# A change to a kernel

A Trainium2 kernel in Tile for eight cores. Each change is traced through the code before it is run; then its result is given, and at the end why.

## The inputs

From the reference program:

~~~python
kernel_name = 'mk_audio_tower_d1_tok_audfeat512_r4_3d3e04'
~~~

The reference program's inputs, by name, type and shape, before any split over the cores:

~~~text
x: bfloat16 [32, 375, 128]
L0_tok_W: bfloat16 [128, 640]
L0_tok_b: bfloat16 [128]
L0_tok_gamma: bfloat16 [128]
L0_tok_beta: bfloat16 [128]
L0_attn_Wqkv: bfloat16 [128, 384]
L0_attn_bqkv: bfloat16 [384]
L0_attn_Wout: bfloat16 [128, 128]
L0_attn_bout: bfloat16 [128]
L0_attn_ln_gamma: bfloat16 [128]
L0_attn_ln_beta: bfloat16 [128]
L0_attn_decay_logits: bfloat16 [8]
L0_ffn_gate_w: bfloat16 [8, 128]
L0_ffn_w1: bfloat16 [8, 128, 128]
L0_ffn_b1: bfloat16 [8, 128]
L0_ffn_w2: bfloat16 [8, 128, 128]
L0_ffn_b2: bfloat16 [8, 128]
L0_ffn_sw1: bfloat16 [128, 128]
L0_ffn_sb1: bfloat16 [128]
L0_ffn_sw2: bfloat16 [128, 128]
L0_ffn_sb2: bfloat16 [128]
~~~

## The kernel

This version passes the check below. Parts that the changes do not touch are left out, as marked.

~~~python
import random
from concourse import mybir
import concourse.bass as bass
from concourse.libnrt import PhysicalAddress, get_dma_mask_from_physical, logical_to_physical_core_id
F32 = mybir.dt.float32
BF = mybir.dt.bfloat16
AF = mybir.ActivationFunctionType
OP = mybir.AluOpType
AX = mybir.AxisListType
ET = mybir.EngineType
NB = 4
T = 371
TP = 384
EPS = 1e-5
def input_shard_spec():
    return {"x": (("core_a", "core_b", "hbm"), None, None)}
class Graph:
    NBANK = 7
    TICK = 3413.0
    def __init__(self):
        self.ops = []
# ... lines 22 to 25 left out
    def op(self, eng, dur, fn, r=(), w=(), ps=(), lat=0, bias=0, alt=(), cols=None, after=()):
        i = len(self.ops)
        deps = set(after)
        for s in tuple(r) + tuple(ps):
            deps.update(self.writers.get(s, ()))
        for s in tuple(w):
            deps.update(self.writers.get(s, ()))
            deps.update(self.readers.get(s, ()))
        for s in r:
            self.readers.setdefault(s, set()).add(i)
        for s in tuple(w) + (tuple(ps) if eng == "PE" else ()):
            self.writers.setdefault(s, set()).add(i)
        for s in ps:
            self.psrefs.setdefault(s, set()).add(i)
        ch = [(eng, dur, fn)] + list(alt)
        self.ops.append(dict(lab=f"{w}{ps}", ch=ch, deps=sorted(deps), ps=tuple(ps), lat=lat, bias=bias, after=after,
                             cols=dur * 1.2 if cols is None else cols))
        return i
    @staticmethod
    def hop(a, b):
        if a == b:
            return 0 if a == "PE" else 130
        if a == "PE":
            return 200
# ... lines 50 to 56 stand in the diff
        for i, o in enumerate(self.ops):
            for d in o["deps"]:
                succ[d].append(i)
        cp = [0.0] * n
        for i in range(n - 1, -1, -1):
# ... lines 62 to 68 stand in the diff
        free = {}
        banks = [0.0] * self.NBANK
        psleft = {s: len(v) for s, v in self.psrefs.items()}
        held = {}
        order, bankof = [], {}
        ticks = {}
        arrive = [None] * n
        while ready:
# ... lines 77 to 80 left out
            for i in ready:
                o = self.ops[i]
                need = [s for s in o["ps"] if s not in held]
                if need and mfree is None:
                    continue
                bt = None
                for c, (eng, dur, fn) in enumerate(o["ch"]):
                    t = free.get(eng, 0.0)
                    for d in o["deps"]:
                        e, de, lat = done[d]
# ... lines 91 to 115 stand in the diff
                ticks[k] = ticks.get(k, 0) + o["cols"]
            for s in o["ps"]:
                if s not in held:
                    k = min((k for k in range(self.NBANK) if k not in taken), key=lambda k: banks[k])
                    held[s] = k
                    taken.add(k)
                    bankof[s] = k
            end = t + dur
            free[eng] = end
            done[i] = (end, eng, o["lat"])
            for s in o["ps"]:
                psleft[s] -= 1
# ... lines 128 to 152 stand in the diff
    out = outs[0]
    V, S, G, P = nc.vector, nc.scalar, nc.gpsimd, nc.tensor
    x = ins["x"]
    g = Graph()
    op = g.op
    with (
        tc.sbuf_pool(name="const", bufs=1) as cp,
        tc.psum_pool(name="ps", bufs=1) as pp,
        tc.tile_pool(name="dr", bufs=1, space=bass.MemoryType.DRAM) as dr,
    ):
        S.preload_act_table_set("natural_log_exp_and_others")
        banks = [pp.tile([128, 512], F32, name=f"bank{k}") for k in range(8)]
        fz = cp.tile([128, 256], BF, name="fz")
        def ps(sym, p, shape, dt=F32):
            ap = banks[g.bank[sym]][:]
            if dt is BF:
                ap = ap.bitcast(BF)
            n = 1
            for d in shape:
                n *= d
            ap = ap[0:p, 0:n]
            if len(shape) == 2:
                ap = ap.rearrange("p (a b) -> p a b", b=shape[1])
            elif len(shape) == 3:
                ap = ap.rearrange("p (a b c) -> p a b c", b=shape[1], c=shape[2])
            return ap
        def sb(name, shape, dt=BF):
            return cp.tile(shape, dt, name=name)
# ... lines 181 to 185 left out
        vecs = sb("vecs", [32, 128])
        wqkv_raw = sb("wqkv_raw", [128, 384])
        wout_raw = sb("wout_raw", [128, 128])
        bvrow = sb("bvrow", [128, 128])
        gam3 = sb("gam3", [128, 128])
        dec_bc = sb("dec_bc", [128, 8])
        w1 = sb("w1", [128, 9, 128])
        w2 = sb("w2", [128, 9, 128])
        b2 = sb("b2", [128, 128])
        ident = sb("ident", [128, 128])
# ... lines 196 to 198 left out
        cmat = sb("cmat", [128, 128])
        bmask = sb("bmask", [128, 8, 17])
        emask = sb("emask", [128, 2], F32)
        sel = sb("sel", [128, 3, 128])
        selg = sb("selg", [128, 3, 128])
        sel9 = sb("sel9", [128, 8, 128])
        tix = sb("tix", [128, 3, 8], F32)
        lbase = sb("lbase", [128, 8], F32)
        lnb = sb("lnb", [128, 8], F32)
        lt0 = sb("lt0", [128, 3, 8], F32)
        LT = sb("LT", [128, 3, 8], F32)
        epst = sb("epst", [128, 3, 8], F32)
        LTb = sb("LTb", [128, 3, 8, 16])
        WT = sb("WT", [128, 5, 128])
        colA = sb("colA", [128, 4], F32)
        cols = sb("cols", [128, 32], F32)
        colk = sb("colk", [128, 1], F32)
# ... lines 216 to 219 left out
        wq = sb("wq", [128, 384])
        rs_ = sb("rs_", [128, 1], F32)
        wz = sb("wz", [128, 128])
        colb = sb("colb", [128, 10])
        gateT = sb("gateT", [128, 8])
        boc = sb("boc", [128, 1], F32)
        w1c = sb("w1c", [128, 9, 128])
        allst = sb("allst", [128, 8, 24], F32)
# ... lines 228 to 230 left out
        ad = sb("ad", [128, 3], F32)
        xv = x[:, :, :].rearrange("b (p j) f -> p b j f", j=3)
        xi = []
        def dma(q, eng, o, i, r=(), w=(), lat=2200, bias=0):
            k = op(q, 400, lambda: eng.dma_start(out=o, in_=i), r=r, w=w, lat=lat, bias=bias,
                   after=() if bias or q != "SP" else tuple(xi))
            if bias and q == "SP":
                xi.append(k)
        with tc.collective(replica_groups=[list(range(8))], shared_outs=[allst[:], land[:]], sems=1 + NB) as cc:
# ... lines 240 to 248 left out
            VS = []
            def vload(a, b, src):
                VS.append(f"vecs{a}")
                dma("SP", nc.sync, vecs[a:b, :], src, r=["vecs"], w=[f"vecs{a}"])
            vload(3, 5, ins["L0_attn_bqkv"][0:256].rearrange("(o c) -> o c", o=2))
            vload(23, 24, row("L0_attn_ln_beta"))
            dma("SP", nc.sync, wqkv_raw[:], ins["L0_attn_Wqkv"][:, :], w=["wqkvr"])
            vload(22, 23, row("L0_attn_bout"))
            vload(14, 22, ins["L0_ffn_gate_w"][:, :])
            dma("SP", nc.sync, bvrow[0:1, :], ins["L0_attn_bqkv"][256:384].rearrange("(o c) -> o c", o=1), r=["bvz"], w=["bvrow"])
            dma("SP", nc.sync, wout_raw[:], ins["L0_attn_Wout"][:, :], w=["woutr"])
            vload(5, 6, row("L0_ffn_sb1"))
            vload(6, 14, ins["L0_ffn_b1"][:, :])
            dma("SP", nc.sync, w1[:, 0:8], ins["L0_ffn_w1"][:, :, :].rearrange("e h f -> h e f"), w=["w1"], lat=4000)
            dma("SP", nc.sync, w1[:, 8], ins["L0_ffn_sw1"][:, :], w=["w1s"])
            dma("SP", nc.sync, w2[:, 0:8], ins["L0_ffn_w2"][:, :, :].rearrange("e f h -> f e h"), w=["w2"], lat=4000)
            dma("SP", nc.sync, w2[:, 8], ins["L0_ffn_sw2"][:, :], w=["w2s"])
            dma("SP", nc.sync, b2[0:8, :], ins["L0_ffn_b2"][:, :], r=["b2z"], w=["b2"])
            dma("SP", nc.sync, b2[8:9, :], row("L0_ffn_sb2"), r=["b2z"], w=["b2s"])
            def mk_ident():
# ... lines 269 to 275 stand in the diff
               w=["gam3"], lat=2500)
            op("DVE", 80, lambda: V.memset(r[:, :, T:TP], 0.0), w=["rpad"])
            op("DVE", 150, lambda: V.memset(ones_row[:], 1.0), w=["ones_row"])
            op("DVE", 20, lambda: V.memset(ocol[:], 1.0 / 128), w=["ocol"])
            op("DVE", 20, lambda: V.memset(epsc[:], EPS), w=["epsc"])
            def mk_mask():
                G.memset(mask01[:], 1.0)
                G.affine_select(out=mask01[:], in_=mask01[:], compare_op=OP.is_ge, fill=0.0, base=0,
                                pattern=[[1, 128]], channel_multiplier=-1)
            op("POOL", 400, mk_mask, w=["mask01"])
            def mk_bmask():
                G.memset(bmask[:], 1.0)
                G.affine_select(out=bmask[:], in_=bmask[:], compare_op=OP.is_ge, fill=0.0, base=0,
                                pattern=[[-16, 8], [0, 17]], channel_multiplier=1)
# ... lines 290 to 317 stand in the diff
                    P.transpose(pw[:, i, :], wt_raw[:, i * 128:(i + 1) * 128], ident[:])
            op("PE", 540, t_w, r=["wt", "ident"], ps=["pw"], bias=20)
            op("DVE", 400, lambda: V.tensor_copy(WT[:], ps("pw", 128, [5, 128], BF)), ps=["pw"], w=["WT"], bias=20)
# ... lines 321 to 353 stand in the diff
                    for j in range(3):
                        P.transpose(px[:, j, 0:125], x_sb[:, b, j, :], ident[0:125, 0:125])
                op("PE", 320, t_x, r=[f"x{b}", "ident"], ps=[f"px{b}"], bias=20)
                def c_x(b=b):
                    o = xT[:, b, :].rearrange("f (p j) -> f p j", j=3)
                    i = ps(f"px{b}", 128, [3, 128], BF)[:, :, 0:125].rearrange("f j p -> f p j")
                    return o, i
                op("ACT", 363, lambda c_x=c_x: S.copy(*c_x()), alt=[("DVE", 455, lambda c_x=c_x: V.tensor_copy(*c_x()))], ps=[f"px{b}"], w=[f"xT{b}"], bias=20)
                def m_x(b=b):
                    ph = ps(f"ph{b}", 128, [T])
                    for i in range(5):
                        P.matmul(ph, WT[:, i, :], xT[:, b, i:i + T], start=(i == 0), stop=(i == 4))
                op("PE", 1545, m_x, r=[f"xT{b}", "WT"], ps=[f"ph{b}"], bias=20)
# ... lines 367 to 372 stand in the diff
                cc.wait_inc(cc.sems[0], 16, acquire=[allst[:]])
            op("POOL", 50, xchg, r=[f"bst{b}" for b in range(NB)], w=["allst"], lat=1100, bias=20)
            op("DVE", 300, lambda: V.bn_aggr(mv[:], allst[:]), r=["allst"], w=["mv"], bias=20)
            op("ACT", 100, lambda: S.activation(gv[:, 3:4], mv[:, 1:2], AF.Ln, bias=epsc[:, 0:1]), r=["mv", "epsc"], w=["gv3"], bias=20)
            op("ACT", 100, lambda: S.activation(gv[:, 2:3], gv[:, 3:4], AF.Exp, scale=-0.5), r=["gv3"], w=["gv2"], bias=20)
            op("DVE", 70, lambda: V.tensor_scalar(gv[:, 1:2], mv[:, 0:1], -1.0, None, OP.mult), r=["mv"], w=["gv1"], bias=20)
            op("DVE", 70, lambda: V.tensor_tensor(ad[:, 0:1], gv[:, 2:3], colA[:, 1:2], OP.mult), r=["gv2", "colA"], w=["ad0"], bias=20)
# ... lines 380 to 385 stand in the diff
                def t(name, shape, dt=BF):
                    return cp.tile(shape, dt, name=f"{name}_{b}")
                def o(eng, dur, fn, r=(), w=(), ps_=(), lat=0, alt=(), cols=None):
                    glob = {"ad", "cols", "colA", "colk", "ident", "ocol", "sel", "selg", "wq", "LT", "LTb", "epst", "bvrow",
                            "ones_row", "emask", "mask01", "bmask", "wz", "boc", "gateT", "w1c0", "w1c3", "w1c6", "w2", "w2s",
                            "b2", "b2s", "rpad", "ad0", "ad2", "r0", "sel9"}
                    f_ = lambda L: [s if s in glob else N(s) for s in L]
                    op(eng, dur, fn, r=f_(r), w=f_(w), ps=f_(ps_), lat=lat, bias=bi, alt=alt, cols=cols)
                def rstd_ops(src, n, p, name, srcsym):
                    lnv = t(name + "l", [p, n], F32)
                    rr = t(name, [p, n])
                    o("ACT", 96, lambda: S.activation(lnv[:], src, AF.Ln), r=[srcsym], w=[name + "l"])
                    o("ACT", 96, lambda: S.activation(rr[:], lnv[:], AF.Exp, scale=-0.5), r=[name + "l"], w=[name])
                    return rr
                def bcast_ops(rr, rsym, p, sl, slsym, name):
                    rT = t(name + "T", [128, p])
                    o("POOL", 140, lambda: G.memset(rT[:], 0.0), w=[name + "T"])
                    o("PE", 60, lambda: P.transpose(ps(N(name + "t"), 3, [p], BF), rr[:], ident[0:p, 0:p]),
                      r=[rsym, "ident"], ps_=[name + "t"])
                    o("DVE", 131, lambda: V.tensor_copy(rT[0:3], ps(N(name + "t"), 3, [p], BF)), ps_=[name + "t"], w=[name + "T"])
# ... lines 406 to 411 left out
                def meanvar_ops(src, srcq, w, name, s1, s2):
                    ss = t(name + "s", [w, 3], F32)
                    ve = t(name + "v", [w, 3], F32)
                    def f():
                        pst = ps(N(name), w, [3, 2])
                        for j in range(3):
                            P.matmul(pst[:, j, 0:1], src[:, j * w:(j + 1) * w], ocol[:], start=True, stop=True)
                            P.matmul(pst[:, j, 1:2], srcq[:, j * w:(j + 1) * w], ocol[:], start=True, stop=True)
                    o("PE", 180, f, r=[s1, s2, "ocol"], ps_=[name], cols=6)
                    o("ACT", 75, lambda: S.activation(ss[:], ps(N(name), w, [3, 2])[:, :, 0], AF.Square), ps_=[name], w=[name + "s"])
                    o("DVE", 75, lambda: V.scalar_tensor_tensor(ve[:], ps(N(name), w, [3, 2])[:, :, 1], EPS, ss[:], OP.add, OP.subtract),
# ... lines 423 to 425 left out
                hr = t("hr", [128, 372])
                hq = t("hq", [128, TP])
                xh = t("xh", [128, TP])
                big1 = t("big1", [128, 9 * 372])
                E2 = big1[:, 0:2 * TP].rearrange("p (w t) -> p w t", w=2)
                Rk = big1[:, 2 * TP:3 * TP]
                Em = big1[:, 3 * TP:5 * TP].rearrange("p (w t) -> p w t", w=2)
                h1 = big1[:].rearrange("p (e t) -> p e t", e=9)
                f = t("f", [128, 2, TP])
# ... lines 435 to 440 stand in the diff
                vp = t("vp", [128, 3, 8, 17])
                o("DVE", 85, lambda: V.tensor_copy(vp[:, :, :, 16], LT[:]), r=["LT"], w=["vp1"])
                o("DVE", 290, lambda: V.tensor_scalar(h[:], r[:, b, :], ad[:, 0:1], ad[:, 1:2], OP.mult, OP.add),
# ... lines 444 to 450 stand in the diff
                o("DVE", 470, lambda: V.tensor_tensor(xh[:], prs(), h[:], OP.mult), r=["h"], ps_=["b1"], w=["xh"])
                for w in (1, 0):
                    pn = f"pqk{w}"
                    o("PE", 320, lambda w=w, pn=pn: P.matmul(ps(N(pn), 128, [TP]), wq[:, w * 128:(w + 1) * 128], xh[:],
                                                            start=True, stop=True), r=["xh", "wq"], ps_=[pn])
                    o("ACT", 464, lambda w=w, pn=pn: S.activation(E2[:, w, :], ps(N(pn), 128, [TP]), AF.Exp,
                                                                  bias=cols[:, 3 + w:4 + w]), r=["cols"], ps_=[pn], w=[f"E{w}"])
                    o("DVE", 170, lambda w=w: V.tensor_scalar(Em[:, w, :], E2[:, w, :], 1.0, None, OP.min),
                      r=[f"E{w}"], w=[f"Em{w}"])
                    if w == 1:
                        o("ACT", 464, lambda w=w, pn=pn: S.activation(Rk, ps(N(pn), 128, [TP]), AF.Relu,
                                                                      bias=cols[:, 3 + w:4 + w]), r=["cols"], ps_=[pn], w=["Rk"])
                        o("POOL", 864, lambda: G.tensor_tensor(f[:, 1, :], Em[:, 1, :], Rk, OP.add), r=["Em1", "Rk"], w=["f1"],
                          alt=[("DVE", 270, lambda: V.tensor_tensor(f[:, 1, :], Em[:, 1, :], Rk, OP.add))])
                    else:
                        o("DVE", 530, lambda w=w, pn=pn: V.scalar_tensor_tensor(f[:, 0, :], ps(N(pn), 128, [TP]), colk[:, 0:1],
                                                                               Em[:, 0, :], OP.add, OP.max),
                          r=["Em0", "colk"], ps_=[pn], w=["f0"])
                def mm_v():
                    pvv = ps(N("pvv"), 128, [3, 128])
                    for j in range(3):
                        P.matmul(pvv[:, j, :], xh[:, j * 128:(j + 1) * 128], wq[:, 256:384], start=True, stop=False)
                        P.matmul(pvv[:, j, :], ones_row[:], bvrow[:], start=False, stop=True)
                o("PE", 660, mm_v, r=["xh", "wq", "ones_row", "bvrow"], ps_=["pvv"])
                o("DVE", 470, lambda: V.tensor_tensor(vp[:, :, :, 0:16],
                                                      ps(N("pvv"), 128, [3, 128]).rearrange("p j (h f) -> p j h f", f=16),
# ... lines 477 to 483 stand in the diff
                        P.transpose(pkt[:, j, :], f[:, 1, j * 128:(j + 1) * 128], ident[:])
                o("PE", 214, t_k, r=["f1", "ident"], ps_=["pkt"])
                o("ACT", 264, lambda: S.copy(kt[:], ps(N("pkt"), 128, [2, 128], BF)), ps_=["pkt"], w=["kt"],
                  alt=[("DVE", 330, lambda: V.tensor_copy(kt[:], ps(N("pkt"), 128, [2, 128], BF)))])
                def mm_s():
                    pS = ps(N("pS"), 128, [2, 136])
                    v0 = vp[:, 0].rearrange("p h f -> p (h f)")
                    v1 = vp[:, 1].rearrange("p h f -> p (h f)")
                    P.matmul(pS[:, 0, :], kt[:, 0, :], v0, start=True, stop=True)
                    P.matmul(pS[:, 1, :], kt[:, 0, :], v0, start=True, stop=False)
                    P.matmul(pS[:, 1, :], kt[:, 1, :], v1, start=False, stop=True)
                o("PE", 330, mm_s, r=["kt", "vp", "vp1"], ps_=["pS"])
                o("DVE", 350, lambda: V.tensor_tensor(Sb[:], ps(N("pS"), 128, [2, 136]),
                                                      bmask[:].rearrange("p h f -> p (h f)").unsqueeze(1).to_broadcast([128, 2, 136]),
                                                      OP.mult), r=["bmask"], ps_=["pS"], w=["Sb"])
                for i, js in ((0, (0, 1)), (2, (0, 1)), (1, (0, 1)), (3, (0, 1)), (0, (2,)), (2, (2,)), (1, (2,)), (3, (2,))):
                    nj = len(js)
                    pn = f"pA{i}{js[0]}"
                    def mm_a(i=i, js=js, nj=nj, pn=pn):
                        pA = ps(N(pn), 128, [nj, 2, 128])
                        for k, j in enumerate(js):
                            P.matmul(pA[:, k], f[32 * i:32 * i + 32, 1, j * 128:(j + 1) * 128],
                                     qm[32 * i:32 * i + 32, :, j * 128:(j + 1) * 128], start=True, stop=True,
                                     tile_position=(32 * i, 0))
                    o("PE", 215 * nj, mm_a, r=["f1", "qm0", "qm1"], ps_=[pn], cols=64 * nj)
# ... lines 509 to 524 stand in the diff
                        if j:
                            P.matmul(po[:, j].rearrange("p h f -> p (h f)"), f[:, 0, j * 128:(j + 1) * 128], Sb[:, j - 1, :],
                                     start=True, stop=False, skip_group_check=True)
                        for hd in range(8):
                            P.matmul(po[:, j, hd, :], A[:, hd // 2, j, hd % 2, :], vp[:, j, hd, :],
                                     start=(j == 0), stop=True, skip_group_check=True)
                    o("PE", 300, mm_o, r=[f"A{j}{i}" for i in range(4)] + ["vp", "vp1", "f0"] + (["Sb"] if j else []), ps_=["po"])
# ... lines 532 to 535 left out
                o("DVE", 95, lambda: V.tensor_tensor(den[:], pov()[:, :, :, 16], epst[:], OP.add), r=["epst"], ps_=["po"], w=["den"])
                o("DVE", 220, lambda: V.reciprocal(rec[:], den[:]), r=["den"], w=["rec"])
                o("DVE", 470, lambda: V.tensor_tensor(on[:], pov()[:, :, :, 0:16], rec[:].unsqueeze(3).to_broadcast([128, 3, 8, 16]),
                                                      OP.mult), r=["rec"], ps_=["po"], w=["on"])
                oT = t("oT", [128, TP])
                def t_o():
                    pot = ps(N("pot"), 128, [3, 128], BF)
                    for j in range(3):
                        P.transpose(pot[:, j, :], on[:, j].rearrange("p h f -> p (h f)"), ident[:])
                o("PE", 320, t_o, r=["on", "ident"], ps_=["pot"])
                o("ACT", 371, lambda: S.copy(oT[:], ps(N("pot"), 128, [3 * 128], BF)), ps_=["pot"], w=["oT"],
                  alt=[("DVE", 465, lambda: V.tensor_copy(oT[:], ps(N("pot"), 128, [3 * 128], BF)))])
                zs = t("zs", [128, 372])
                zq = t("zq", [128, 372])
                o("PE", 310, lambda: P.matmul(ps(N("pzz"), 128, [372]), wz[:], oT[:, 0:372], start=True, stop=True),
                  r=["wz", "oT"], ps_=["pzz"])
                o("ACT", 454, lambda: S.activation(zs[:], ps(N("pzz"), 128, [372]), AF.Identity, bias=boc[:, 0:1]),
# ... lines 553 to 559 stand in the diff
                        P.matmul(pzv[:, j:j + 1], zq[:, j * 124:(j + 1) * 124], ocol[:], start=True, stop=True)
                o("PE", 90, mm_zv, r=["zq", "ocol"], ps_=["pzv"])
                zv = t("zv", [124, 3], F32)
                o("DVE", 75, lambda: V.tensor_scalar(zv[:], ps(N("pzv"), 124, [3]), EPS, None, OP.add), ps_=["pzv"], w=["zv"])
                rz = rstd_ops(zv[:], 3, 124, "rz", "zv")
                prz = bcast_ops(rz, "rz", 124, selg, "selg", "b2c")
                t1 = t("t1", [128, 372])
# ... lines 567 to 577 stand in the diff
                x2 = t("x2", [128, 372])
                o("DVE", 460, lambda: V.tensor_tensor(x2[:], pr2(), h2[:], OP.mult), r=["h2"], ps_=["b3"], w=["x2"])
                def mm_g():
                    pg = ps(N("pg"), 124, [3, 8])
                    for j in range(3):
                        P.matmul(pg[:, j, :], x2[:, j * 124:(j + 1) * 124], gateT[:], start=True, stop=True)
                o("PE", 90, mm_g, r=["x2", "gateT"], ps_=["pg"])
                m8 = t("m8", [124, 3, 8], F32)
                dl = t("dl", [124, 3, 8], F32)
                ge = t("ge", [124, 3, 8], F32)
                ex = t("ex", [124, 3, 8], F32)
                em = t("em", [124, 3, 8], F32)
                zz = t("zz", [124, 2, 3], F32)
                dn = t("dn", [124, 3], F32)
                rd = t("rd", [124, 3], F32)
# ... lines 593 to 599 stand in the diff
                for j in range(3):
                    o("DVE", 73, lambda j=j: V.max(out=m8[:, j, :], in_=pgv()[:, j, :]), ps_=["pg"], w=[f"m8{j}"])
                ms = ["m80", "m81", "m82"]
                o("DVE", 94, lambda: V.tensor_tensor(dl[:], pgv(), m8[:, :, 0:1].to_broadcast([124, 3, 8]), OP.subtract),
                  r=ms, ps_=["pg"], w=["dl"])
                o("ACT", 113, lambda: S.activation(ex[:], dl[:], AF.Exp), r=["dl"], w=["ex"])
                o("DVE", 94, lambda: V.tensor_tensor(ge[:], pgv(), m8[:, :, 1:2].to_broadcast([124, 3, 8]), OP.is_ge),
                  r=ms, ps_=["pg"], w=["ge"])
                o("DVE", 94, lambda: V.tensor_tensor(em[:], ge[:], ex[:], OP.mult), r=["ge", "ex"], w=["em"])
                o("DVE", 94, lambda: V.tensor_reduce(out=zz[:, 0], in_=ex[:], op=OP.add, axis=AX.X), r=["ex"], w=["zz0"])
                o("DVE", 94, lambda: V.tensor_reduce(out=zz[:, 1], in_=em[:], op=OP.add, axis=AX.X), r=["em"], w=["zz1"])
                o("DVE", 72, lambda: V.scalar_tensor_tensor(dn[:], zz[:, 0], 1e-20, zz[:, 1], OP.mult, OP.add), r=["zz0", "zz1"], w=["dn"])
                o("DVE", 88, lambda: V.reciprocal(rd[:], dn[:]), r=["dn"], w=["rd"])
                o("DVE", 94, lambda: V.tensor_tensor(cw[:, :, 0:8], em[:], rd[:].unsqueeze(2).to_broadcast([124, 3, 8]), OP.mult),
                  r=["em", "rd"], w=["cw"])
                def t_c():
                    pct = ps(N("pct"), 9, [3, 124], BF)
                    for j in range(3):
                        P.transpose(pct[:, j, :], cw[:, j, :], ident[0:124, 0:124])
                o("PE", 320, t_c, r=["cw", "ident"], ps_=["pct"])
                o("ACT", 361, lambda: S.copy(cT[0:9], ps(N("pct"), 9, [372], BF)), ps_=["pct"], w=["cT"],
                  alt=[("DVE", 455, lambda: V.tensor_copy(cT[0:9], ps(N("pct"), 9, [372], BF)))])
# ... lines 622 to 628 left out
                for e in (8, 0, 1, 2, 3, 4, 5, 6, 7):
                    pn = f"pz{e}"
                    o("PE", 310, lambda e=e, pn=pn: P.matmul(ps(N(pn), 128, [372]), w1c[:, e, :], x2[:], start=True, stop=True),
                      r=["x2", "w1c0", "w1c3", "w1c6"], ps_=[pn])
                    o("ACT", 454, lambda e=e, pn=pn: S.activation(h1[:, e, :], ps(N(pn), 128, [372]), AF.Relu,
                                                                  bias=cols[:, 6 + e:7 + e] if e < 8 else cols[:, 5:6]),
                      r=["cols"], ps_=[pn], w=[f"h1{e}"],
                      alt=[("DVE", 520, lambda e=e, pn=pn: V.tensor_scalar(h1[:, e, :], ps(N(pn), 128, [372]),
                                                                           cols[:, 6 + e:7 + e] if e < 8 else cols[:, 5:6], 0.0,
                                                                           OP.add, OP.max))])
                if b != NB - 1:
                    for e in range(0, 8, 2):
                        hcf = lambda en, e=e: en.tensor_tensor(hc[:, e:e + 2, :], h1[:, e:e + 2, :], C[:, e:e + 2, :], OP.mult)
                        o("DVE", 456, lambda hcf=hcf: hcf(V), r=[f"h1{e}", f"h1{e + 1}", f"C{e // 4}"], w=[f"hc{e}"],
                          alt=[("POOL", 1545, lambda hcf=hcf: hcf(G))])
                else:
                    for e in range(8):
                        pn = f"pC{e}"
                        o("PE", 310, lambda e=e, pn=pn: P.matmul(ps(N(pn), 128, [372]), sel9[:, e, :], cT[:], start=True, stop=True),
                          r=["cT", "sel9"], ps_=[pn])
                        o("DVE", 455, lambda e=e, pn=pn: V.tensor_tensor(hc[:, e, :], ps(N(pn), 128, [372]), h1[:, e, :], OP.mult),
                          r=[f"h1{e}"], ps_=[pn], w=[f"hc{e}"])
                tv = lambda ap: ap.rearrange("p (t j) -> p j t", j=3)
                def py1():
                    py = ps(N("py"), 124, [3, 128])
# ... lines 654 to 660 left out
                        py = ps(N("py"), 124, [3, 128])
# ... lines 662 to 693 left out
            V.memset(fz[:], 0.0)
            filler = lambda: P.matmul(banks[7][:, 0:256], fz[:, 0:128], fz[:], start=True, stop=True)
            for b in range(NB):
                g.op("PE", 0, lambda: None, r=[f"r{b}"], w=[f"r.{b}"])
                batch(b)
            for b in range(NB):
# ... lines 700 to 704 stand in the diff
~~~

## The check

Each version is built for the chip and then run in the instruction-level simulator with its race detector on. The run must end, and the outputs must be finite and agree with the reference within bounds. A version can fail by a data race, a semaphore race, a deadlock, NaN or inf, wrong values, a read of memory that it has not written, or a refusal by the build. The simulator fills memory that was never written with NaN and refuses most reads of bytes that still belong to an earlier tile. Tile gives a tile its slot at its first write; tiles of one tag take their slots in the order in which the code first writes them, while other ready work may be reordered; a deadlock over slots is found when the kernel is built.

## Change 1, to the kernel above

~~~diff
--- before.py
+++ after.py
@@ -50,7 +50,7 @@
         if b == "PE":
             return 175
         return 150
-    def schedule(self, gain, win, seed=0, jitter=0.0):
+    def schedule(self, gain, win, load=1.0, seed=0, jitter=0.0):
         rng = random.Random(seed)
         n = len(self.ops)
         succ = [[] for _ in range(n)]
@@ -62,7 +62,7 @@
             o = self.ops[i]
             cp[i] = o["ch"][0][1] * (0.6 if o["ch"][0][0] == "PE" else 1.0) + max(
                 [(o["lat"] or self.hop(o["ch"][0][0], self.ops[s]["ch"][0][0])) + cp[s] for s in succ[i]], default=0)
-        pri = [cp[i] + gain * self.ops[i]["bias"] + rng.uniform(-jitter, jitter) for i in range(n)]
+        pri = [cp[i] + (1e6 if self.ops[i]["bias"] >= 20 else gain * self.ops[i]["bias"]) + rng.uniform(-jitter, jitter) for i in range(n)]
         left = [len(o["deps"]) for o in self.ops]
         ready = {i for i in range(n) if not left[i]}
         done = [None] * n
@@ -91,25 +91,16 @@
                         t = max(t, e + (0 if d in o["after"] else lat or self.hop(de, eng)))
                     if need:
                         t = max(t, mfree)
-                    if bt is None or t + dur < bt[0]:
-                        bt = (t + dur, t, c)
+                    cost = t + dur * (load if eng == "DVE" else 1.0)
+                    if bt is None or cost < bt[0]:
+                        bt = (cost, t, c)
                 cand.append((bt[1], i, bt[2]))
             assert cand, "psum deadlock"
             tmin = min(c[0] for c in cand)
             t, i, c = max((c for c in cand if c[0] <= tmin + win), key=lambda c: pri[c[1]])
             o = self.ops[i]
             eng, dur, fn = o["ch"][c]
-            fill = 0
             if eng == "PE":
-                f0 = free.get("PE", 0.0)
-                while True:
-                    k = int(f0 // self.TICK)
-                    fd = 256 / (1.95 if ticks.get(k - 1, 0) >= 3060 else 1.2)
-                    if f0 + fd + 60 > t or ticks.get(k, 0) > 3300:
-                        break
-                    fill += 1
-                    f0 += fd
-                    ticks[int(f0 // self.TICK)] = ticks.get(int(f0 // self.TICK), 0) + 256
                 if ticks.get(int(t // self.TICK) - 1, 0) >= 3060:
                     dur = dur * 0.62
                 k = int((t + dur) // self.TICK)
@@ -128,25 +119,23 @@
                 if not psleft[s]:
                     banks[held.pop(s)] = end + (175 if eng != "PE" else 0)
             ready.discard(i)
-            order.append((t, i, c, fill))
+            order.append((t, i, c))
             for s in succ[i]:
                 left[s] -= 1
                 if not left[s]:
                     ready.add(s)
         assert len(order) == n
         return max(d[0] for d in done), order, bankof
-    def emit(self, trials, filler):
+    def emit(self, trials):
         best = None
         for tr in trials:
             res = self.schedule(*tr)
             if best is None or res[0] < best[0]:
                 best = res
         self.bank = best[2]
-        for t, i, c, fill in best[1]:
-            for _ in range(fill):
-                filler()
+        for t, i, c in best[1]:
             ret = self.ops[i]["ch"][c][2]()
-            print("EMIT", int(t), int(self.ops[i]["ch"][c][1]), self.ops[i]["ch"][c][0], fill, getattr(getattr(ret, "ins", ret), "name", None), self.ops[i]["lab"])
+            print("EMIT", int(t), int(self.ops[i]["ch"][c][1]), self.ops[i]["ch"][c][0], 0, getattr(getattr(ret, "ins", ret), "name", None), self.ops[i]["lab"])
         print("PRED", best[0]); return best[0]
 def kernel(tc, ins, outs):
     nc = tc.nc
@@ -269,7 +258,7 @@
                 G.memset(ident[:], 1.0)
                 G.affine_select(out=ident[:], in_=ident[:], compare_op=OP.is_equal, fill=0.0, base=0,
                                 pattern=[[1, 128]], channel_multiplier=-1)
-            op("POOL", 400, mk_ident, w=["ident"])
+            op("POOL", 2390, mk_ident, w=["ident"])
             op("POOL", 600, lambda: G.dma_start(out=dec_bc[:], in_=ins["L0_attn_decay_logits"][:].partition_broadcast(128)),
                w=["dec"], lat=2500)
             op("POOL", 600, lambda: G.dma_start(out=gam3[:], in_=ins["L0_attn_ln_gamma"][:].partition_broadcast(128)),
@@ -290,28 +279,9 @@
                 G.affine_select(out=bmask[:], in_=bmask[:], compare_op=OP.is_ge, fill=0.0, base=15,
                                 pattern=[[16, 8], [0, 17]], channel_multiplier=-1)
             op("POOL", 750, mk_bmask, w=["bmask"])
-            def mk_emask():
-                for w in range(2):
-                    V.tensor_reduce(out=emask[:, w:w + 1], in_=bmask[:, w:8:2, 0:1].rearrange("p h o -> p o h"),
-                                    op=OP.add, axis=AX.X)
-            op("DVE", 150, mk_emask, r=["bmask", "bst0"], w=["emask"])
             op("DVE", 110, lambda: V.tensor_scalar(cmat[:], ident[:], -1.0 / 128, None, OP.add), r=["ident"], w=["cmat"])
             op("DVE", 470, lambda: V.tensor_copy(sel[:], ident[:, 0:3].unsqueeze(2).to_broadcast([128, 3, 128])),
-               r=["ident", "bst0"], w=["sel"])
-            op("POOL", 2000, lambda: G.tensor_copy(sel9[:], ident[:, 0:8].unsqueeze(2).to_broadcast([128, 8, 128])),
-               r=["ident", "allst"], w=["sel9"])
-            op("DVE", 280, lambda: V.tensor_tensor(selg[:], sel[:], gam3[:].unsqueeze(1).to_broadcast([128, 3, 128]), OP.mult),
-               r=["sel", "gam3"], w=["selg"])
-            op("POOL", 110, lambda: G.iota(tix[:], pattern=[[128, 3], [0, 8]], base=0, channel_multiplier=1,
-                                           allow_small_or_imprecise_dtypes=True), w=["tix"])
-            op("ACT", 100, lambda: S.activation(lbase[:], dec_bc[:], AF.Exp, scale=-1.0), r=["dec", "bst0"], w=["lbase"])
-            op("ACT", 100, lambda: S.activation(lnb[:], lbase[:], AF.Ln, bias=1.0), r=["lbase"], w=["lnb"])
-            op("DVE", 100, lambda: V.tensor_tensor(lt0[:], tix[:], lnb[:].unsqueeze(1).to_broadcast([128, 3, 8]), OP.mult),
-               r=["tix", "lnb"], w=["lt0"])
-            op("ACT", 110, lambda: S.activation(LT[:], lt0[:], AF.Exp), r=["lt0"], w=["LT"])
-            op("DVE", 85, lambda: V.tensor_scalar(epst[:], LT[:], 4.0 * EPS, None, OP.mult), r=["LT"], w=["epst"])
-            op("DVE", 280, lambda: V.tensor_copy(LTb[:], LT[:].unsqueeze(3).to_broadcast([128, 3, 8, 16])),
-               r=["LT"], w=["LTb"])
+               r=["ident"], w=["sel"])
             def t_w():
                 pw = ps("pw", 128, [5, 128], BF)
                 for i in range(5):
@@ -321,33 +291,6 @@
             op("PE", 30, lambda: P.transpose(ps("pva", 128, [4], BF)[:, 0:3], vecA[:], ident[0:3, 0:3]),
                r=["vecA0", "vecA1", "vecA2", "ident"], ps=["pva"])
             op("DVE", 80, lambda: V.tensor_copy(colA[:, 0:3], ps("pva", 128, [4], BF)[:, 0:3]), ps=["pva"], w=["colA"])
-            op("PE", 30, lambda: P.transpose(ps("pv", 128, [32], BF), vecs[:], ident[0:32, 0:32]),
-               r=VS + ["ident", "r1"], ps=["pv"])
-            op("DVE", 100, lambda: V.tensor_copy(cols[:], ps("pv", 128, [32], BF)), ps=["pv"], w=["cols"])
-            op("DVE", 70, lambda: V.tensor_scalar(colk[:], cols[:, 3:4], 1.0, None, OP.add), r=["cols"], w=["colk"])
-            op("PE", 160, lambda: P.matmul(ps("pq", 128, [384]), cmat[:], wqkv_raw[:], start=True, stop=True),
-               r=["cmat", "wqkvr", "r2"], ps=["pq"])
-            op("ACT", 371, lambda: S.copy(wq[:], ps("pq", 128, [384])), ps=["pq"], w=["wq"], alt=[("DVE", 465, lambda: V.tensor_copy(wq[:], ps("pq", 128, [384])))])
-            def mk_wz():
-                V.tensor_reduce(out=rs_[:], in_=wout_raw[:], op=OP.add, axis=AX.X)
-                V.tensor_scalar(rs_[:], rs_[:], 1.0 / 128, None, OP.mult)
-                V.tensor_scalar(wz[:], wout_raw[:], rs_[:, 0:1], None, OP.subtract)
-            op("DVE", 550, mk_wz, r=["woutr", "bst1"], w=["wz"])
-            op("DVE", 80, lambda: V.tensor_copy(colb[:, 0:9], cols[:, 14:23]), r=["cols"], w=["colb"])
-            op("PE", 30, lambda: P.matmul(ps("pgc", 128, [9]), cmat[:], colb[:, 0:9], start=True, stop=True),
-               r=["cmat", "colb"], ps=["pgc"])
-            def cp_g():
-                V.tensor_copy(gateT[:], ps("pgc", 128, [9])[:, 0:8])
-                V.tensor_copy(boc[:], ps("pgc", 128, [9])[:, 8:9])
-            op("DVE", 150, cp_g, ps=["pgc"], w=["gateT", "boc"])
-            for e in range(0, 9, 3):
-                def mm_w1(e=e):
-                    P.matmul(ps(f"pw1{e}", 128, [384]), cmat[:], w1[:, e:e + 3, :].rearrange("p e f -> p (e f)"),
-                             start=True, stop=True)
-                op("PE", 160, mm_w1, r=["w1", "w1s", "cmat", "r3"], ps=[f"pw1{e}"])
-                op("ACT", 371, lambda e=e: S.copy(w1c[:, e:e + 3, :].rearrange("p e f -> p (e f)"), ps(f"pw1{e}", 128, [384])),
-                   ps=[f"pw1{e}"], w=[f"w1c{e}"], alt=[("DVE", 465, lambda e=e: V.tensor_copy(
-                       w1c[:, e:e + 3, :].rearrange("p e f -> p (e f)"), ps(f"pw1{e}", 128, [384])))])
             for b in range(NB):
                 def t_x(b=b):
                     px = ps(f"px{b}", 128, [3, 128], BF)
@@ -367,6 +310,9 @@
                 op("ACT", 453, lambda b=b: S.activation(r[:, b, 0:T], ps(f"ph{b}", 128, [T]), AF.Relu, bias=colA[:, 0:1]),
                    r=["colA"], ps=[f"ph{b}"], w=[f"r{b}"], bias=20)
                 op("DVE", 455, lambda b=b: V.bn_stats(bst[:, b, :], r[:, b, 0:T]), r=[f"r{b}"], w=[f"bst{b}"], bias=20)
+            last = len(g.ops) - 1
+            def lop(*a, **k):
+                op(*a, after=(last,), **k)
             def xchg():
                 cc.remote_dma_broadcast_einops(allst[:], bst[:].rearrange("p b f -> p (b f)"), remote_sem=cc.sems[0],
                                                repeat="R p f -> S p R f")
@@ -380,6 +326,52 @@
             op("DVE", 70, lambda: V.scalar_tensor_tensor(ad[:, 1:2], ad[:, 0:1], gv[:, 1:2], colA[:, 2:3], OP.mult, OP.add),
                r=["ad0", "gv1", "colA"], w=["ad"], bias=20)
             op("DVE", 70, lambda: V.tensor_tensor(ad[:, 2:3], ad[:, 1:2], cols[:, 23:24], OP.add), r=["ad", "cols"], w=["ad2"])
+            def mk_emask():
+                for w in range(2):
+                    V.tensor_reduce(out=emask[:, w:w + 1], in_=bmask[:, w:8:2, 0:1].rearrange("p h o -> p o h"),
+                                    op=OP.add, axis=AX.X)
+            lop("DVE", 150, mk_emask, r=["bmask"], w=["emask"])
+            lop("POOL", 2000, lambda: G.tensor_copy(sel9[:], ident[:, 0:8].unsqueeze(2).to_broadcast([128, 8, 128])),
+               r=["ident"], w=["sel9"])
+            lop("DVE", 280, lambda: V.tensor_tensor(selg[:], sel[:], gam3[:].unsqueeze(1).to_broadcast([128, 3, 128]), OP.mult),
+               r=["sel", "gam3"], w=["selg"])
+            lop("POOL", 110, lambda: G.iota(tix[:], pattern=[[128, 3], [0, 8]], base=0, channel_multiplier=1,
+                                           allow_small_or_imprecise_dtypes=True), w=["tix"])
+            lop("ACT", 100, lambda: S.activation(lbase[:], dec_bc[:], AF.Exp, scale=-1.0), r=["dec"], w=["lbase"])
+            lop("ACT", 100, lambda: S.activation(lnb[:], lbase[:], AF.Ln, bias=1.0), r=["lbase"], w=["lnb"])
+            lop("DVE", 100, lambda: V.tensor_tensor(lt0[:], tix[:], lnb[:].unsqueeze(1).to_broadcast([128, 3, 8]), OP.mult),
+               r=["tix", "lnb"], w=["lt0"])
+            lop("ACT", 110, lambda: S.activation(LT[:], lt0[:], AF.Exp), r=["lt0"], w=["LT"])
+            lop("DVE", 85, lambda: V.tensor_scalar(epst[:], LT[:], 4.0 * EPS, None, OP.mult), r=["LT"], w=["epst"])
+            lop("DVE", 280, lambda: V.tensor_copy(LTb[:], LT[:].unsqueeze(3).to_broadcast([128, 3, 8, 16])),
+               r=["LT"], w=["LTb"])
+            lop("PE", 30, lambda: P.transpose(ps("pv", 128, [32], BF), vecs[:], ident[0:32, 0:32]),
+               r=VS + ["ident"], ps=["pv"])
+            lop("DVE", 100, lambda: V.tensor_copy(cols[:], ps("pv", 128, [32], BF)), ps=["pv"], w=["cols"])
+            lop("DVE", 70, lambda: V.tensor_scalar(colk[:], cols[:, 3:4], 1.0, None, OP.add), r=["cols"], w=["colk"])
+            lop("PE", 160, lambda: P.matmul(ps("pq", 128, [384]), cmat[:], wqkv_raw[:], start=True, stop=True),
+               r=["cmat", "wqkvr"], ps=["pq"])
+            lop("ACT", 371, lambda: S.copy(wq[:], ps("pq", 128, [384])), ps=["pq"], w=["wq"], alt=[("DVE", 465, lambda: V.tensor_copy(wq[:], ps("pq", 128, [384])))])
+            def mk_wz():
+                V.tensor_reduce(out=rs_[:], in_=wout_raw[:], op=OP.add, axis=AX.X)
+                V.tensor_scalar(rs_[:], rs_[:], 1.0 / 128, None, OP.mult)
+                V.tensor_scalar(wz[:], wout_raw[:], rs_[:, 0:1], None, OP.subtract)
+            lop("DVE", 550, mk_wz, r=["woutr"], w=["wz"])
+            lop("DVE", 80, lambda: V.tensor_copy(colb[:, 0:9], cols[:, 14:23]), r=["cols"], w=["colb"])
+            lop("PE", 30, lambda: P.matmul(ps("pgc", 128, [9]), cmat[:], colb[:, 0:9], start=True, stop=True),
+               r=["cmat", "colb"], ps=["pgc"])
+            def cp_g():
+                V.tensor_copy(gateT[:], ps("pgc", 128, [9])[:, 0:8])
+                V.tensor_copy(boc[:], ps("pgc", 128, [9])[:, 8:9])
+            lop("DVE", 150, cp_g, ps=["pgc"], w=["gateT", "boc"])
+            for e in range(0, 9, 3):
+                def mm_w1(e=e):
+                    P.matmul(ps(f"pw1{e}", 128, [384]), cmat[:], w1[:, e:e + 3, :].rearrange("p e f -> p (e f)"),
+                             start=True, stop=True)
+                lop("PE", 160, mm_w1, r=["w1", "w1s", "cmat"], ps=[f"pw1{e}"])
+                lop("ACT", 371, lambda e=e: S.copy(w1c[:, e:e + 3, :].rearrange("p e f -> p (e f)"), ps(f"pw1{e}", 128, [384])),
+                   ps=[f"pw1{e}"], w=[f"w1c{e}"], alt=[("DVE", 465, lambda e=e: V.tensor_copy(
+                       w1c[:, e:e + 3, :].rearrange("p e f -> p (e f)"), ps(f"pw1{e}", 128, [384])))])
             def batch(b):
                 bi = NB - 1 - b
                 N = lambda s: f"{s}.{b}"
@@ -435,6 +427,7 @@
                 qm = t("qm", [128, 2, TP])
                 kt = t("kt", [128, 2, 128])
                 Sb = t("Sb", [128, 2, 136])
+                big3 = t("big3", [128, 8 * 372])
                 big2 = t("big2", [128, 3 * 4 * 2 * 128])
                 A = big2[:].rearrange("p (i j w t) -> p i j w t", j=3, i=4, w=2)
                 hc = big2[:, 0:8 * 372].rearrange("p (e t) -> p e t", e=8)
@@ -444,7 +437,8 @@
                   r=["ad", "ad0", "r", "rpad"], w=["h"],
                   alt=[("ACT", 510, lambda: S.activation(h[:], r[:, b, :], AF.Identity, scale=ad[:, 0:1], bias=ad[:, 1:2]))])
                 o("DVE", 270, lambda: V.tensor_tensor(hq[:], h[:], h[:], OP.mult), r=["h"], w=["hq"],
-                  alt=[("ACT", 415, lambda: S.activation(hq[:], h[:], AF.Square))])
+                  alt=[("ACT", 415, lambda: S.activation(hq[:], h[:], AF.Square)),
+                       ("POOL", 860, lambda: G.tensor_tensor(hq[:], h[:], h[:], OP.mult))])
                 ve = meanvar_ops(h, hq, 128, "l1", "h", "hq")
                 rs1 = rstd_ops(ve, 3, 128, "rs1", "l1v")
                 prs = bcast_ops(rs1, "rs1", 128, sel, "sel", "b1")
@@ -477,7 +471,8 @@
                                                       LTb[:], OP.mult), r=["LTb"], ps_=["pvv"], w=["vp"])
                 for w in range(2):
                     o("DVE", 229, lambda w=w: V.tensor_scalar(qm[:, w, :], f[:, 0, :], emask[:, w:w + 1], None, OP.mult),
-                      r=["f0", "emask"], w=[f"qm{w}"])
+                      r=["f0", "emask"], w=[f"qm{w}"],
+                      alt=[("ACT", 510, lambda w=w: S.activation(qm[:, w, :], f[:, 0, :], AF.Copy, scale=emask[:, w:w + 1]))])
                 def t_k():
                     pkt = ps(N("pkt"), 128, [2, 128], BF)
                     for j in range(2):
@@ -509,16 +504,17 @@
                     mk = mask01[:].unsqueeze(1).to_broadcast([128, 2 * nj, 128])
                     Ao = A[:, i, js[0]:js[0] + nj].rearrange("p j w t -> p (j w) t")
                     An = [f"A{j}{i}" for j in js]
-                    if i < 2:
+                    if i < 1:
                         o("DVE", 65 + 267 * nj, lambda Ao=Ao, pn=pn, mk=mk, nj=nj: V.tensor_tensor(
                             Ao, ps(N(pn), 128, [2 * nj, 128]), mk, OP.mult), r=["mask01"], ps_=[pn], w=An)
                     else:
-                        at = t(f"at{i}{js[0]}", [128, 2 * nj, 128])
-                        o("ACT", 51 + 214 * nj, lambda at=at, pn=pn, nj=nj: S.copy(at[:], ps(N(pn), 128, [2 * nj, 128])),
+                        ao = (i - 1) * 768 + js[0] * 256
+                        at = big3[:, ao:ao + 256 * nj].rearrange("p (k t) -> p k t", t=128)
+                        o("ACT", 51 + 214 * nj, lambda at=at, pn=pn, nj=nj: S.copy(at, ps(N(pn), 128, [2 * nj, 128])),
                           ps_=[pn], w=["at" + pn])
-                        o("POOL", 90 + 530 * nj, lambda at=at, Ao=Ao, mk=mk: G.tensor_tensor(Ao, at[:], mk, OP.mult),
+                        o("POOL", 90 + 530 * nj, lambda at=at, Ao=Ao, mk=mk: G.tensor_tensor(Ao, at, mk, OP.mult),
                           r=["mask01", "at" + pn], w=An,
-                          alt=[("DVE", 65 + 135 * nj, lambda at=at, Ao=Ao, mk=mk: V.tensor_tensor(Ao, at[:], mk, OP.mult))])
+                          alt=[("DVE", 65 + 135 * nj, lambda at=at, Ao=Ao, mk=mk: V.tensor_tensor(Ao, at, mk, OP.mult))])
                 for j in range(3):
                     def mm_o(j=j):
                         po = ps(N("po"), 128, [24, 17]).rearrange("p (j h) f -> p j h f", h=8)
@@ -553,7 +549,8 @@
                   r=["boc"], ps_=["pzz"], w=["zs"],
                   alt=[("DVE", 520, lambda: V.tensor_scalar(zs[:], ps(N("pzz"), 128, [372]), boc[:, 0:1], None, OP.add))])
                 o("DVE", 263, lambda: V.tensor_tensor(zq[:], zs[:], zs[:], OP.mult), r=["zs"], w=["zq"],
-                  alt=[("ACT", 405, lambda: S.activation(zq[:], zs[:], AF.Square))])
+                  alt=[("ACT", 405, lambda: S.activation(zq[:], zs[:], AF.Square)),
+                       ("POOL", 860, lambda: G.tensor_tensor(zq[:], zs[:], zs[:], OP.mult))])
                 def mm_zv():
                     pzv = ps(N("pzv"), 124, [3])
                     for j in range(3):
@@ -567,11 +564,14 @@
                 h2 = t("h2", [128, 372])
                 h2q = t("h2q", [128, 372])
                 o("DVE", 286, lambda: V.tensor_scalar(hr[:], r[:, b, 0:372], ad[:, 0:1], ad[:, 2:3], OP.mult, OP.add),
-                  r=["ad2", "ad0", "r", "rpad"], w=["hr"])
+                  r=["ad2", "ad0", "r", "rpad"], w=["hr"],
+                  alt=[("ACT", 510, lambda: S.activation(hr[:], r[:, b, 0:372], AF.Identity, scale=ad[:, 0:1], bias=ad[:, 2:3]))])
                 o("DVE", 460, lambda: V.tensor_tensor(t1[:], prz(), zs[:], OP.mult), r=["zs"], ps_=["b2c"], w=["t1"])
-                o("DVE", 263, lambda: V.tensor_tensor(h2[:], t1[:], hr[:], OP.add), r=["t1", "hr"], w=["h2"])
+                o("DVE", 263, lambda: V.tensor_tensor(h2[:], t1[:], hr[:], OP.add), r=["t1", "hr"], w=["h2"],
+                  alt=[("POOL", 860, lambda: G.tensor_tensor(h2[:], t1[:], hr[:], OP.add))])
                 o("DVE", 263, lambda: V.tensor_tensor(h2q[:], h2[:], h2[:], OP.mult), r=["h2"], w=["h2q"],
-                  alt=[("ACT", 405, lambda: S.activation(h2q[:], h2[:], AF.Square))])
+                  alt=[("ACT", 405, lambda: S.activation(h2q[:], h2[:], AF.Square)),
+                       ("POOL", 860, lambda: G.tensor_tensor(h2q[:], h2[:], h2[:], OP.mult))])
                 ve2 = meanvar_ops(h2, h2q, 124, "l2", "h2", "h2q")
                 r2 = rstd_ops(ve2, 3, 124, "r2", "l2v")
                 pr2 = bcast_ops(r2, "r2", 124, sel, "sel", "b3")
@@ -593,7 +593,7 @@
                 cw = t("cw", [124, 3, 9])
                 cT = t("cT", [128, 372])
                 o("POOL", 400, lambda: G.memset(cT[:], 0.0), w=["cT"])
-                C = t("C", [128, 8, 372])
+                C = big3[:].rearrange("p (e t) -> p e t", e=8)
                 cdr = dr.tile([8, 372], BF, name=f"cdr_{b}")
                 o("DVE", 35, lambda: V.memset(cw[:], 1.0), r=["r"], w=["cw"])
                 pgv = lambda: ps(N("pg"), 124, [3, 8])
@@ -700,5 +700,6 @@
                 op("SP", 1200, lambda b=b: recv(b), r=[f"sent.{b}"] + [f"C1.{k}" for k in range(NB - 1)], w=[f"done.{b}"], bias=-9)
             for _ in range(10):
                 filler()
-            trials = [(gn, wn) for gn in (0, 1000, 2000, 4000, 6000, 8000, 12000) for wn in (20, 60, 150)]
-            pred = g.emit(trials, filler)
+            trials = [(gn, wn, ld) for gn in (0, 1000, 2000, 4000, 6000, 8000, 12000) for wn in (20, 60, 150)
+                      for ld in (1.0, 1.5, 2.0)]
+            pred = g.emit(trials)
~~~

### Trace

1. The hunks, in order.
- `schedule` gains `load`, and the priority uses a flat 1e6 for bias 20 and above. The choice among alternatives scales DVE time by `load`.
- The filler loop and the `fill` element are removed from `schedule` and `emit`.
- `mk_ident` gets another duration number.
- A block of constant preparation (`emask`, `sel9`, `selg`, `tix`, `lbase` to `LTb`, `cols`, `colk`, `wq`, `wz`, `colb`, `gateT`, `boc`, `w1c`) leaves the place before the batch-stem loop. `sel` stays but loses `bst0`.
- `last` and `lop` are added, and the block returns as `lop` calls after the `ad2` line.
- `big3` [128, 2976] BF is added. The `at…` tiles and `C` become views of it, and the `i < 2` split becomes `i < 1`.
- POOL and ACT alternatives are added for `hq`, `qm`, `zq`, `hr`, `h2` and `h2q`.
- `trials` become triples, and `emit` loses its filler argument.

2. Signatures. `self.schedule(*tr)` with `(gn, wn, ld)` binds gain, win and load. `order.append((t, i, c))` matches `for t, i, c in best[1]`, and `g.emit(trials)` matches `def emit(self, trials)`. `filler` still exists for `for _ in range(10)`, and bank 7 stays outside `NBANK = 7`. The call shapes are consistent.

3. `lop`: `op(*a, after=(last,), **k)`. No `lop` call passes `after` itself, so no keyword is given twice. `last` is the index of batch 3's `bn_stats`, already in `self.ops`. The moved ops therefore start after `bst3` and lose the waits on `bst0`, `bst1`, `r1` to `r3` and `allst`. Those were placement waits: `emask` reads only `bmask`, `sel9` only `ident`, and `w1c` only `w1`, `w1s` and `cmat`. Each of these names is written by an op traced earlier, so no data goes missing on these waits.

4. What does moving a write do to the reads around it? `op` builds dependences at call time: `for s in tuple(r) + tuple(ps): deps.update(self.writers.get(s, ()))`. A reader depends only on writers already registered. A writer does `deps.update(self.readers.get(s, ()))`, so it is placed after every reader already registered. Trace order thus decides the direction of the edge, and each moved name needs its first reader looked at.

5. First readers, by name. `emask`, `sel9`, `selg`, `LT`, `LTb`, `epst`, `wq`, `wz`, `boc`, `gateT`, `w1c` and `colk` are read in `batch` or inside the moved block after their writer. `batch(b)` is called after the block, so these hold. `cols` differs: the unmoved line `op("DVE", 70, lambda: V.tensor_tensor(ad[:, 2:3], ad[:, 1:2], cols[:, 23:24], OP.add), r=["ad", "cols"], w=["ad2"])` stands directly before `def mk_emask()`. The write `lop("DVE", 100, lambda: V.tensor_copy(cols[:], ps("pv", ...)), ps=["pv"], w=["cols"])` now comes after it.

6. Running that by hand. At the `ad2` call `writers["cols"]` has no printed entry, because the earlier `op` on `cols` is deleted. Its deps are only the writer of `ad`, and `readers["cols"] = {ad2}`. At the `lop` call the deps are the `pv` transpose, `last`, and `readers["cols"]`, which is `ad2`. So `cols` depends on `ad2`. `schedule` moves an op into `ready` only when `left[s]` reaches zero, so in every one of the 7 × 3 × 3 = 63 trials `ad2` is appended before the `cols` copy. `emit` calls the lambdas in that order.

7. Can Tile undo this? Tile derives dependences from the order of the emitted instructions, and at the `ad2` instruction `cols` has had no write. The later copy is then ordered behind the read as write-after-read. Nothing makes the addition wait for the copy. Before the change the `cols` op preceded the `ad2` line in trace order, so the read followed the write.

8. Is there another writer of `cols[:, 23:24]`? In the printed code only the `tensor_copy(cols[:], …)` writes it, and `cols = sb("cols", [128, 32], F32)` only makes the tile. Lines 196 to 198, 216 to 219 and 240 to 248 are left out and are not guessed at. On the printed lines, 128 partitions × 4 bytes are read with no bytes ever written there. Downstream, `hr` takes `ad[:, 2:3]` as its addend and feeds `h2` in all four batches.

9. Does the new edge close a cycle? `ad2` needs `ad`, which needs `ad0`, `gv1`, `colA` and the exchange. None of them needs `cols`. The `pv` transpose may hold one of seven banks until `ad2` is done, and `ad2` needs no bank. No cycle forms here.

10. `big3` views. For i = 1, js = (0, 1): 0 to 512. For i = 2, js = (0, 1): 768 to 1280. For i = 3, js = (2,): `ao` = 1536 + 512 = 2048, ending at 2304, below 2976. The slots (i − 1)·768 + 256·j are disjoint. `C` overlays them, but `cw` and `cT` derive from `pg`, `x2`, `on` and `po`, and `po` reads every `A`, so all `at` reads precede the routing weights. The lines that write `C` are left out. The change also drops the `at` tiles and the separate `C`, so space shrinks.

11. New operands. The POOL alternatives `hq`, `zq`, `h2` and `h2q` touch only SBUF tiles, which suits the Trainium skill's PSUM page, where GpSimd has no PSUM access. The ACT alternative for `qm` uses a per-partition `scale` from `emask`; the skill's ScalarE page allows scale as a [128,1] pointer operand. `hr` on ACT uses scale and bias the same way as `h` did. These are legal.

12. Weighing. The `cols` fault is met on every schedule, because the graph itself forces the read first. It is an unwritten tile read, which would be reported before the NaN it holds can spread into `hr`; NaN in the values is the second form. No wait cycle or illegal operand was found to come earlier. The forecast is a failure by a read of `cols` before its first write.

Verdict before the run: it reads memory that it has not written, or goes out of bounds (chance of passing: 3 in 100).

### Result

The version read memory that it had not written, or went out of bounds.

~~~text
concourse.bass_interp.WorkerFailure: Worker process crashed during simulation: 1 (exit code 1), 2 (exit code 1), 4 (exit code 1), 5 (exit code 1), 6 (exit code 1), 7 (exit code 1), 8 (exit code 1)
Worker 1 raised RuntimeError: Attempt to read data for sbuf tensor cols_143 (id: 38) accessed memory that's uninitialized
(The other workers' errors are in this exception's `raised`, and on stderr.)
~~~

## Trying a fix

Steps 5 to 8 found this fault. The message's `cols_143` (id 38) is the tile `cols`, and the uninitialized bytes are `cols[:, 23:24]`, read by the `ad2` addition. The repair registers that addition after the `cols` copy; the moved block stays where the change put it.

~~~diff
--- before.py
+++ after.py
@@ -326,5 +326,4 @@
             op("DVE", 70, lambda: V.scalar_tensor_tensor(ad[:, 1:2], ad[:, 0:1], gv[:, 1:2], colA[:, 2:3], OP.mult, OP.add),
                r=["ad0", "gv1", "colA"], w=["ad"], bias=20)
-            op("DVE", 70, lambda: V.tensor_tensor(ad[:, 2:3], ad[:, 1:2], cols[:, 23:24], OP.add), r=["ad", "cols"], w=["ad2"])
             def mk_emask():
                 for w in range(2):
@@ -349,4 +348,5 @@
                r=VS + ["ident"], ps=["pv"])
             lop("DVE", 100, lambda: V.tensor_copy(cols[:], ps("pv", 128, [32], BF)), ps=["pv"], w=["cols"])
+            op("DVE", 70, lambda: V.tensor_tensor(ad[:, 2:3], ad[:, 1:2], cols[:, 23:24], OP.add), r=["ad", "cols"], w=["ad2"])
             lop("DVE", 70, lambda: V.tensor_scalar(colk[:], cols[:, 3:4], 1.0, None, OP.add), r=["cols"], w=["colk"])
             lop("PE", 160, lambda: P.matmul(ps("pq", 128, [384]), cmat[:], wqkv_raw[:], start=True, stop=True),
~~~

The addition now finds the copy in `writers["cols"]`, so all 63 schedules emit the copy first, and `hr` in `batch` still follows `ad2`. No tile or byte is added, and no cycle forms, since the copy needs only `pv` and `last`. The schedules shift, so the seven banks could meet another order. A fault in the shared `big3` or in left-out lines, hidden until now, is the larger remaining risk. Chance of passing: 87 in 100.

The patched version passed the check.

The run confirms that tracing the `ad2` addition after the copy is enough for the check; the patched version was not run on a chip. The patch cures the fault: the added edge is the data dependence itself. It gives up no part of the change, and `ad2` waits for no more than its operands. Moving the `pv` transpose and the `cols` copy above the addition, still as `lop` calls, would give the same order.

## Why change 1 failed

The graph's `op` gives a reader dependences only on writers already in `self.writers`, while a writer waits for every reader already in `self.readers`. In the kernel before the change, the `cols` copy stood above the `ad2` line, and that trace order alone protected the read.

A chip would be harmed too, by the code: the emitted order adds whatever those SBUF bytes hold, and `hr` takes `ad[:, 2:3]` as its addend. Not run on a chip.

The trace in hindsight. The forecast was right, by the true cause. Steps 4 to 7 decided it. Step 9's bank count and step 10's slices (2048 to 2304, below 2976) hold. The memsets of `cT` and `cw`, which step 10 passes over, need no `pg`, but they write neither `C` nor an `at` view, so its conclusion about the routing weights stands. Steps 8 and 10 mention left-out lines. The message settles step 8's doubt: no unseen line wrote those bytes in time. The patched version moved only the `ad2` line and passed, which fits steps 5 and 6.

To carry over. When operations move within a builder that derives dependences in trace order, check for each moved write that every reader that needs its value, including readers left in place, is still traced after it. A reader that needs the value from before that write must stay traced ahead of it.
